# Cross-attention with tanh-bounded scores and a three-cycle coupled feed-forward update

A Trainium2 kernel in raw Bass, and a series of changes to it. Each change is traced through the code, then its result is given.

The kernel walks over batches in attention slots, the engines handling different batches in one slot, and after every eight batches an ffn slot runs three coupling cycles on two chunks of four batches. Sync loads and stores, gpsimd normalises, the tensor engine does matmuls and transposes into eight PSUM banks, the scalar engine applies tanh, exp and gelu, and the vector engine does statistics, copies, division and updates. All order between engines comes from counting semaphores, and the `Waits` object leaves out a wait whose count its engine has already awaited. On the tensor engine `read_by` records which count means that a bank has been read, and `claim` waits for that count before the next write. `X_BANK` (bank 7) is shared by the attention features, the projection and the normalised features.

## The inputs

The reference program's inputs, by name, type and shape:

~~~text
x: float32 [64, 256, 256]
ctx_1024: float32 [64, 120, 256]
mask_Bx1xS2_bk0: bool [64, 1, 120]
L0_xattn_W_out: float32 [256, 256]
L0_xattn_scale: float32 []
L0_xattn_log_C: float32 []
L0_ffn_cn_w1: float32 [256, 256]
L0_ffn_cn_b1: float32 [256]
L0_ffn_cn_w2: float32 [256, 128]
L0_ffn_cn_b2: float32 [128]
L0_ffn_cn_w3: float32 [128, 64]
L0_ffn_cn_b3: float32 [64]
L0_ffn_cn_w4: float32 [64, 1]
L0_ffn_cn_b4: float32 [1]
L0_ffn_gc_w1: float32 [256, 128]
L0_ffn_gc_b1: float32 [128]
L0_ffn_gc_w2: float32 [128, 64]
L0_ffn_gc_b2: float32 [64]
L0_ffn_gc_w3: float32 [64, 1]
L0_ffn_gc_b3: float32 [1]
L0_ffn_adaptive_range: float32 [1]
~~~

## The kernel

This version passes the check below.

~~~python
from contextlib import ExitStack
import concourse.bass as bass
from concourse import mybir
ALU = mybir.AluOpType
ACT = mybir.ActivationFunctionType
AX = mybir.AxisListType
F32 = mybir.dt.float32
F16 = mybir.dt.float16
U8 = mybir.dt.uint8
P = 128
EPS = 1e-5
MASKED = -1e30
EXP_ROOM = 64.0
Q_SCALE = 256.0
K_SCALE = 256.0
TINY = 1e-30
class Waits:
    def __init__(self, eng):
        self.eng, self.seen = eng, {}
    def __call__(self, sem, n):
        if n > self.seen.get(sem.name, 0):
            self.eng.wait_ge(sem, n)
            self.seen[sem.name] = n
def xattn_ffn_kernel(nc, x, ctx, mask, W_out, scale, log_C,
                     cn_w1, cn_b1, cn_w2, cn_b2, cn_w3, cn_b3, cn_w4, cn_b4,
                     gc_w1, gc_b1, gc_w2, gc_b2, gc_w3, gc_b3, adaptive_range, out):
    NB, S, E = x.shape
    KEYS = ctx.shape[1]
    H, DH = 16, 16
    TT = S // P
    EK = E // P
    PAIRS = H // 2
    HG = 4
    NG = H // HG
    SLOT = 2 * DH
    M2, M3 = cn_w2.shape[1], cn_w3.shape[1]
    G1, G2 = gc_w1.shape[1], gc_w2.shape[1]
    GROUP = 8
    CB = 4
    CT = CB * S
    HALF = CT // 2
    CYCLES = 3
    NORM_LAG = 3
    LAG = 4
    XR = 16
    NLOAD = 4
    BANK = 512
    NGROUPS = NB // GROUP
    with ExitStack() as stack:
        def sb(name, shape, dt=F32):
            return stack.enter_context(nc.sbuf_tensor(name, shape, dt))
        def sem(name):
            return stack.enter_context(nc.semaphore(name))
        ident = sb("ident", [P, P])
        ident16 = sb("ident16", [P, P], F16)
        ones = sb("ones", [P, P])
        wo_in = sb("wo_in", [P, EK, E])
        wo_t = sb("wo_t", [P, EK, E])
        w1 = sb("w1", [P, EK, E])
        w2 = sb("w2", [P, EK, M2])
        w3 = sb("w3", [P, M3])
        w4col = sb("w4col", [P, 1])
        w4rep = sb("w4rep", [P, 2, P])
        g1 = sb("g1", [P, EK, G1])
        g2 = sb("g2", [P, G2])
        g3col = sb("g3col", [P, 1])
        g3rep = sb("g3rep", [P, P])
        b1 = sb("b1", [P, EK])
        b2 = sb("b2", [P, 1])
        b3 = sb("b3", [P, 1])
        gb1 = sb("gb1", [P, 1])
        gb2 = sb("gb2", [P, 1])
        scal = sb("scal", [P, 8])
        half_b4 = sb("half_b4", [P, 1])
        half_gb3 = sb("half_gb3", [P, 1])
        sign = sb("sign", [P, 1])
        sign_ar = sb("sign_ar", [P, 1])
        cs_tok = sb("cs_tok", [P, 1])
        cs_glob = sb("cs_glob", [P, 1])
        cs_base = sb("cs_base", [P, 1])
        clip = sb("clip", [P, 1])
        shift = sb("shift", [P, 1])
        u_scale = sb("u_scale", [P, 1])
        mask_u8 = sb("mask_u8", [NB, KEYS], U8)
        mask_f = sb("mask_f", [NB, KEYS])
        exp_bias = sb("exp_bias", [KEYS, NB])
        xy = sb("xy", [P, XR, TT * E])
        cbuf = sb("cbuf", [KEYS, NLOAD, E])
        va = sb("va", [KEYS, 3, H, SLOT])
        stats1 = sb("stats1", [P, TT, 6])
        mv1 = sb("mv1", [P, 2, TT, 2])
        rstd1 = sb("rstd1", [P, 2, TT])
        var1 = sb("var1", [P, TT])
        var2 = sb("var2", [P, TT])
        neg_mean1 = sb("neg_mean1", [P, TT])
        neg_mean2 = sb("neg_mean2", [P, TT])
        minus_half = sb("minus_half", [P, TT])
        q_hat = sb("q_hat", [P, TT, E])
        q_hl = sb("q_hl", [P, 2, TT, PAIRS, 2, 2, 2 * DH], F16)
        k_max = sb("k_max", [KEYS, 1])
        k_amax = sb("k_amax", [KEYS, 1])
        k_inv = sb("k_inv", [KEYS, 1])
        t_scale = sb("t_scale", [KEYS, 4, 1])
        k_hat = sb("k_hat", [KEYS, E])
        kz = sb("kz", [KEYS, 2, H, 2, 2, 2 * DH], F16)
        q_st = sb("q_st", [P, 2, PAIRS, S], F16)
        k_st = sb("k_st", [P, 2, H, KEYS], F16)
        probs = sb("probs", [KEYS, 2, H, S])
        o_t = sb("o_t", [P, 2, NG, S])
        inv_sum = sb("inv_sum", [P, TT, H])
        o_tok = sb("o_tok", [P, TT, E])
        of_t = sb("of_t", [P, EK, S])
        stats2 = sb("stats2", [P, TT, 6])
        mv2 = sb("mv2", [P, TT, 2])
        rstd2 = sb("rstd2", [P, TT])
        f_hat = sb("f_hat", [P, TT, E])
        f_t = sb("f_t", [P, EK, GROUP * S])
        f_sum = sb("f_sum", [P, EK, GROUP])
        h1 = sb("h1", [P, 2, EK, CT])
        h2 = sb("h2", [P, 2, CT])
        h3 = sb("h3", [P, 2, HALF])
        coup = sb("coup", [P, 2, CT])
        move = sb("move", [P, EK, CT])
        gh1 = sb("gh1", [P, GROUP])
        gh2 = sb("gh2", [P, GROUP])
        gth = sb("gth", [P, GROUP])
        cs_batch = sb("cs_batch", [P, GROUP])
        ps = stack.enter_context(nc.psum_tensor("ps", [P, 8, BANK], F32))
        ps_flat = ps[:].rearrange("p b n -> p (b n)")
        SCORE_BANKS = ((0, 1), (2, 3))
        PV_BANKS = (4, 5)
        TR_BANK = 6
        X_BANK = 7
        L3_BANKS = (6, 5)
        L4_BANKS = (6, 4)
        def banks(first, n=1):
            return ps_flat[:, first * BANK:(first + n) * BANK]
        s_w = sem("s_w")
        s_mask = sem("s_mask")
        s_ldx = [sem(f"s_ldx{n}") for n in range(NLOAD)]
        s_ldc = [sem(f"s_ldc{n}") for n in range(NLOAD)]
        s_st = [sem(f"s_st{n}") for n in range(XR)]
        s_pool0, s_vec0, s_act0, s_pe0 = sem("s_pool0"), sem("s_vec0"), sem("s_act0"), sem("s_pe0")
        s_va = sem("s_va")
        s_stats = sem("s_stats")
        s_mv = sem("s_mv")
        s_var, s_var2 = sem("s_var"), sem("s_var2")
        s_mean, s_mean2 = sem("s_mean"), sem("s_mean2")
        s_rstd = sem("s_rstd")
        s_qhat = sem("s_qhat")
        s_qhi = sem("s_qhi")
        s_qlo = sem("s_qlo")
        s_qhl, s_kz = sem("s_qhl"), sem("s_kz")
        s_kmax, s_kamax, s_kinv = sem("s_kmax"), sem("s_kamax"), sem("s_kinv")
        s_tsc = sem("s_tsc")
        s_khat, s_khi, s_klo = sem("s_khat"), sem("s_khi"), sem("s_klo")
        s_qtr, s_ktr = sem("s_qtr"), sem("s_ktr")
        s_qst, s_kst = sem("s_qst"), sem("s_kst")
        s_score = sem("s_score")
        s_tanh = sem("s_tanh")
        s_exp = sem("s_exp")
        s_pv = sem("s_pv")
        s_ot = sem("s_ot")
        s_otr = sem("s_otr")
        s_inv = sem("s_inv")
        s_otok = sem("s_otok")
        s_oftr = sem("s_oftr")
        s_oft = sem("s_oft")
        s_proj = sem("s_proj")
        s_y = sem("s_y")
        s_stats2, s_mv2, s_rstd2, s_fhat = sem("s_stats2"), sem("s_mv2"), sem("s_rstd2"), sem("s_fhat")
        s_ftr = sem("s_ftr")
        s_ft = sem("s_ft")
        s_l1 = sem("s_l1")
        s_h1 = sem("s_h1")
        s_l2 = sem("s_l2")
        s_h2 = sem("s_h2")
        s_l3, s_h3 = sem("s_l3"), sem("s_h3")
        s_l4, s_th = sem("s_l4"), sem("s_th")
        s_coup = sem("s_coup")
        s_move = sem("s_move")
        s_upd = sem("s_upd")
        s_glob, s_gact, s_gcs = sem("s_glob"), sem("s_gact"), sem("s_gcs")
        s_back = sem("s_back")
        s_res = sem("s_res")
        n_weights = 0
        block = stack.enter_context(nc.Block())
        def col(ap):
            return ap.rearrange("(p a) -> p a", a=1)
        weight_loads = [
            (wo_in[:], W_out.rearrange("(k p) f -> p k f", p=P)),
            (w1[:], cn_w1.rearrange("(k p) f -> p k f", p=P)),
            (w2[:], cn_w2.rearrange("(k p) f -> p k f", p=P)),
            (w3[:], cn_w3),
            (w4col[0:M3, :], cn_w4), (w4col[M3:P, :], cn_w4),
            (g1[:], gc_w1.rearrange("(k p) f -> p k f", p=P)),
            (g2[:], gc_w2),
            (g3col[0:G2, :], gc_w3),
            (b1[:, 0:1], col(cn_b1[0:P])), (b1[:, 1:2], col(cn_b1[P:E])),
            (b2[:], col(cn_b2)),
            (b3[0:M3, :], col(cn_b3)), (b3[M3:P, :], col(cn_b3)),
            (gb1[:], col(gc_b1)),
            (gb2[0:G2, :], col(gc_b2)),
        ]
        for n, one in enumerate((scale, log_C, cn_b4, gc_b3, adaptive_range)):
            weight_loads.append((scal[:, n:n + 1], one.partition_broadcast(P)))
        n_weights = 16 * len(weight_loads)
        def slots():
            for i in range(-2, NB + LAG + 1):
                yield "attention", i
                done = i - LAG
                if done >= 0 and (done + 1) % GROUP == 0:
                    yield "ffn", done // GROUP
        def passes(g):
            n = g * CYCLES * 2
            for cyc in range(CYCLES):
                yield cyc, n + 2 * cyc, n + 2 * cyc + 1
        @block.sync
        def _(eng):
            wait = Waits(eng)
            eng.dma_start(mask_u8[:], mask.rearrange("b a k -> b (a k)")).then_inc(s_mask, 16)
            def load(b):
                if b >= XR:
                    wait(s_st[b % XR], 16 * (b // XR))
                if b >= NLOAD:
                    wait(s_stats, 2 * (b - NLOAD + 1))
                eng.dma_start(xy[:, b % XR, :], x[b].rearrange("(p t) e -> p (t e)", t=TT)) \
                   .then_inc(s_ldx[b % NLOAD], 16)
                if b >= NLOAD:
                    wait(s_khat, b - NLOAD + 1)
                    wait(s_va, b - NLOAD + 1)
                eng.dma_start(cbuf[:, b % NLOAD, :], ctx[b]).then_inc(s_ldc[b % NLOAD], 16)
            def store(b):
                wait(s_res, b + 1)
                eng.dma_start(out[b].rearrange("(p t) e -> p (t e)", t=TT), xy[:, b % XR, :]) \
                   .then_inc(s_st[b % XR], 16)
            late = []
            for kind, i in slots():
                if kind != "attention":
                    late = list(range(i * GROUP, (i + 1) * GROUP))
                    continue
                for b in late[:2]:
                    store(b)
                late = late[2:]
                if i == -2:
                    load(0)
                    load(1)
                    for dst, src in weight_loads:
                        eng.dma_start(dst, src).then_inc(s_w, 16)
                    load(2)
                elif 0 <= i + 4 < NB and i >= -1:
                    load(i + 4)
            for b in late:
                store(b)
            for n in range(XR):
                eng.wait_ge(s_st[n], 16 * (NB // XR))
        @block.gpsimd
        def _(eng):
            wait = Waits(eng)
            eng.memset(ident[:], 0.0).then_inc(s_pool0, 1)
            eng.memset(sign[:], 1.0).then_inc(s_pool0, 1)
            eng.wait_ge(s_pool0, 2)
            eng.affine_select(out=ident[:], in_=ident[:], compare_op=ALU.not_equal, fill=1.0, base=0,
                              pattern=[[-1, P]], channel_multiplier=1).then_inc(s_pool0, 1)
            eng.affine_select(out=sign[:], in_=sign[:], compare_op=ALU.is_ge, fill=-1.0, base=P // 2 - 1,
                              pattern=[[0, 1]], channel_multiplier=-1).then_inc(s_pool0, 1)
            eng.memset(ones[:], 1.0).then_inc(s_pool0, 1)
            eng.memset(va[:], 1.0).then_inc(s_pool0, 1)
            eng.memset(kz[:], 0.0).then_inc(s_pool0, 1)
            eng.memset(minus_half[:], -0.5).then_inc(s_pool0, 1)
            wait(s_pool0, 8)
            def prepare(b):
                wait(s_mv, 2 * (b + 1))
                if b >= 2:
                    wait(s_qhat, 2 * (b - 1))
                wait(s_rstd, b)
                eng.tensor_scalar(var1[:], mv1[:, b % 2, :, 1], EPS, None, ALU.add).then_inc(s_var, 1)
                wait(s_qhat, 2 * b)
                eng.tensor_scalar(neg_mean1[:], mv1[:, b % 2, :, 0], -1.0, None, ALU.mult).then_inc(s_mean, 1)
                wait(s_var, b + 1)
                eng.tensor_tensor(rstd1[:, b % 2, :], var1[:], minus_half[:], ALU.pow).then_inc(s_rstd, 1)
                wait(s_ldc[b % NLOAD], 16 * (b // NLOAD + 1))
                if b >= 3:
                    wait(s_pv, 2 * (b - 2))
                eng.tensor_scalar(va[:, b % 3, :, 0:DH], cbuf[:, b % NLOAD, :].rearrange("k (h d) -> k h d", d=DH),
                                  1.0, None, ALU.mult).then_inc(s_va, 1)
            def query_hat(b):
                wait(s_rstd, b + 1)
                wait(s_mean, b + 1)
                wait(s_qlo, b)
                for t in range(TT):
                    eng.tensor_scalar(q_hat[:, t, :], xy[:, b % XR, t * E:(t + 1) * E],
                                      neg_mean1[:, t:t + 1], rstd1[:, b % 2, t:t + 1],
                                      ALU.add, ALU.mult).then_inc(s_qhat, 1)
            def key_hat(b):
                wait(s_kinv, b + 1)
                wait(s_klo, b)
                eng.tensor_scalar(k_hat[:], cbuf[:, b % NLOAD, :], k_inv[:, 0:1], K_SCALE, ALU.mult, ALU.mult) \
                   .then_inc(s_khat, 1)
            def norm_2(b):
                wait(s_mv2, 2 * (b + 1))
                wait(s_fhat, 2 * b)
                eng.tensor_scalar(var2[:], mv2[:, :, 1], EPS, None, ALU.add).then_inc(s_var2, 1)
                eng.tensor_scalar(neg_mean2[:], mv2[:, :, 0], -1.0, None, ALU.mult).then_inc(s_mean2, 1)
                wait(s_var2, b + 1)
                eng.tensor_tensor(rstd2[:], var2[:], minus_half[:], ALU.pow).then_inc(s_rstd2, 1)
                wait(s_rstd2, b + 1)
                wait(s_mean2, b + 1)
                wait(s_ftr, b)
                for t in range(TT):
                    eng.tensor_scalar(f_hat[:, t, :], xy[:, b % XR, t * E:(t + 1) * E],
                                      neg_mean2[:, t:t + 1], rstd2[:, t:t + 1], ALU.add, ALU.mult).then_inc(s_fhat, 1)
            for kind, i in slots():
                if kind != "attention":
                    continue
                if 0 <= i - NORM_LAG < NB:
                    norm_2(i - NORM_LAG)
                if i + 2 < NB:
                    prepare(i + 2)
                    query_hat(i + 2)
                    key_hat(i + 2)
        @block.vector
        def _(eng):
            wait = Waits(eng)
            wait(s_pool0, 8)
            eng.tensor_copy(ident16[:], ident[:]).then_inc(s_vec0, 1)
            wait(s_mask, 16)
            eng.tensor_copy(mask_f[:], mask_u8[:]).then_inc(s_vec0, 1)
            def constants():
                wait(s_w, n_weights)
                eng.memset(w4rep[:], 0.0).then_inc(s_vec0, 1)
                eng.tensor_scalar(half_b4[:], scal[:, 2:3], 0.5, None, ALU.mult).then_inc(s_vec0, 1)
                eng.tensor_scalar(half_gb3[:], scal[:, 3:4], 0.5, None, ALU.mult).then_inc(s_vec0, 1)
                eng.tensor_scalar(sign_ar[:], scal[:, 4:5], sign[:, 0:1], None, ALU.mult).then_inc(s_vec0, 1)
                eng.tensor_scalar(cs_base[:], sign[:], 0.1, None, ALU.mult).then_inc(s_vec0, 1)
                eng.tensor_scalar(u_scale[:], scal[:, 0:1], 1.0 / (Q_SCALE * K_SCALE * DH ** 0.5), None, ALU.mult) \
                   .then_inc(s_vec0, 1)
                eng.tensor_scalar(g3rep[0:G2, :], ones[0:G2, :], g3col[0:G2, 0:1], None, ALU.mult).then_inc(s_vec0, 1)
                wait(s_vec0, 9)
                eng.tensor_scalar(w4rep[0:M3, 0, :], ones[0:M3, :], w4col[0:M3, 0:1], None, ALU.mult).then_inc(s_vec0, 1)
                eng.tensor_scalar(w4rep[M3:P, 1, :], ones[M3:P, :], w4col[M3:P, 0:1], None, ALU.mult).then_inc(s_vec0, 1)
                eng.tensor_scalar(cs_tok[:], sign_ar[:], 0.3, None, ALU.mult).then_inc(s_vec0, 1)
                eng.tensor_scalar(cs_glob[:], sign_ar[:], 0.7, None, ALU.mult).then_inc(s_vec0, 1)
                wait(s_act0, 1)
                eng.tensor_scalar(shift[:], clip[:], -EXP_ROOM, 0.0, ALU.add, ALU.max).then_inc(s_vec0, 1)
                wait(s_pe0, 2)
                eng.tensor_copy(wo_t[:].rearrange("p k e -> p (k e)"), banks(X_BANK)).then_inc(s_vec0, 1)
                wait(s_vec0, 15)
                eng.tensor_scalar(exp_bias[:], banks(TR_BANK)[0:KEYS, 0:NB], MASKED, shift[0:KEYS, 0:1],
                                  ALU.mult, ALU.subtract).then_inc(s_vec0, 1)
            def stats(b):
                wait(s_ldx[b % NLOAD], 16 * (b // NLOAD + 1))
                for t in range(TT):
                    wait(s_mv, 2 * b)
                    eng.bn_stats(stats1[:, t, :], xy[:, b % XR, t * E:(t + 1) * E]).then_inc(s_stats, 1)
                if b >= 2:
                    wait(s_rstd, b - 1)
                    wait(s_mean, b - 1)
                for t in range(TT):
                    wait(s_stats, 2 * b + t + 1)
                    eng.bn_aggr(mv1[:, b % 2, t, :], stats1[:, t, :]).then_inc(s_mv, 1)
            def key_max(b):
                wait(s_ldc[b % NLOAD], 16 * (b // NLOAD + 1))
                wait(s_kamax, b)
                eng.tensor_reduce(k_max[:], cbuf[:, b % NLOAD, :], AX.X, ALU.max, apply_absolute_value=True) \
                   .then_inc(s_kmax, 1)
            def key_scale(b):
                wait(s_kmax, b + 1)
                wait(s_tsc, b)
                eng.tensor_scalar(k_amax[:], k_max[:], TINY, None, ALU.max).then_inc(s_kamax, 1)
            def key_inverse(b):
                wait(s_kamax, b + 1)
                wait(s_khat, b)
                eng.reciprocal(k_inv[:], k_amax[:]).then_inc(s_kinv, 1)
                if b >= 4:
                    wait(s_tanh, NG * (b - 3))
                eng.tensor_scalar(t_scale[:, b % 4, :], k_amax[:], u_scale[0:KEYS, 0:1], 1.0, ALU.mult, ALU.mult) \
                   .then_inc(s_tsc, 1)
            HEAD = 4 * 2 * DH
            def kz_heads(b, part):
                z = kz[:, b % 2, 0, part, 0, :]
                return bass.AP(z.tensor, z.offset, [list(z.ap[0]), [2 * HEAD, PAIRS], [HEAD + DH, 2], [1, DH]])
            def key_high(b):
                wait(s_khat, b + 1)
                if b >= 2:
                    wait(s_ktr, 2 * (b - 1))
                eng.tensor_copy(kz_heads(b, 0), k_hat[:].rearrange("k (p j d) -> k p j d", j=2, d=DH)) \
                   .then_inc(s_khi, 1)
            def key_low(b):
                wait(s_khi, b + 1)
                eng.tensor_tensor(kz_heads(b, 1), k_hat[:].rearrange("k (p j d) -> k p j d", j=2, d=DH),
                                  kz_heads(b, 0), ALU.subtract).then_inc(s_klo, 1)
            def key_twice(b):
                wait(s_klo, b + 1)
                eng.tensor_copy(kz[:, b % 2, :, :, 1, :], kz[:, b % 2, :, :, 0, :]).then_inc(s_kz, 1)
            q_pairs = q_hat[:].rearrange("p t (a d) -> p (t a) d", d=2 * DH)
            def q_part(b, part):
                return q_hl[:, b % 2].rearrange("p t a r h d -> p (t a) r h d")[:, :, 0, part, :]
            def query_high(b):
                wait(s_qhat, 2 * (b + 1))
                if b >= 2:
                    wait(s_qtr, 2 * (b - 1))
                eng.tensor_scalar(q_part(b, 0), q_pairs, Q_SCALE, None, ALU.mult).then_inc(s_qhi, 1)
            def query_low(b):
                wait(s_qhi, b + 1)
                eng.scalar_tensor_tensor(q_part(b, 1), q_pairs, Q_SCALE, q_part(b, 0),
                                         ALU.mult, ALU.subtract).then_inc(s_qlo, 1)
            def query_twice(b):
                wait(s_qlo, b + 1)
                both = q_hl[:, b % 2].rearrange("p t a r h d -> p (t a) r (h d)")
                eng.tensor_copy(both[:, :, 1, :], both[:, :, 0, :]).then_inc(s_qhl, 1)
            def q_stack(b, t):
                wait(s_qtr, 2 * b + t + 1)
                if b >= 2:
                    wait(s_score, NG * (b - 1))
                eng.tensor_copy(q_st[:, b % 2, :, t * P:(t + 1) * P],
                                banks(TR_BANK).bitcast(F16).rearrange("p (a q) -> p a q", q=P)).then_inc(s_qst, 1)
            def k_stack(b, n):
                wait(s_ktr, 2 * b + n + 1)
                if b >= 2:
                    wait(s_score, NG * (b - 1))
                eng.tensor_copy(k_st[:, b % 2, n * PAIRS:(n + 1) * PAIRS, :],
                                banks(TR_BANK).bitcast(F16)[:, 0:PAIRS * KEYS].rearrange("p (a q) -> p a q", q=KEYS)) \
                   .then_inc(s_kst, 1)
            def divide(b):
                for t in range(TT):
                    heads = banks(PV_BANKS[t]).rearrange("p (h s) -> p h s", s=SLOT)
                    wait(s_otr, 2 * b + t + 1)
                    wait(s_otok, 2 * (b - 1) + t + 1)
                    eng.reciprocal(inv_sum[:, t, :], heads[:, :, DH]).then_inc(s_inv, 1)
                for t in range(TT):
                    heads = banks(PV_BANKS[t]).rearrange("p (h s) -> p h s", s=SLOT)
                    wait(s_inv, 2 * b + t + 1)
                    wait(s_oftr, b)
                    eng.tensor_tensor(o_tok[:, t, :].rearrange("p (h d) -> p h d", d=DH), heads[:, :, 0:DH],
                                      inv_sum[:, t, :].unsqueeze(2).to_broadcast([P, H, DH]), ALU.mult) \
                       .then_inc(s_otok, 1)
            def attn_features(b):
                wait(s_oftr, b + 1)
                wait(s_proj, b)
                eng.tensor_copy(of_t[:].rearrange("p k q -> p (k q)"), banks(X_BANK)).then_inc(s_oft, 1)
            def residual(b):
                wait(s_proj, b + 1)
                eng.tensor_tensor(xy[:, b % XR, :], xy[:, b % XR, :], banks(X_BANK), ALU.add).then_inc(s_y, 1)
            def stats_2(b):
                wait(s_y, b + 1)
                wait(s_mv2, 2 * b)
                for t in range(TT):
                    eng.bn_stats(stats2[:, t, :], xy[:, b % XR, t * E:(t + 1) * E]).then_inc(s_stats2, 1)
                wait(s_rstd2, b)
                wait(s_mean2, b)
                for t in range(TT):
                    wait(s_stats2, 2 * b + t + 1)
                    eng.bn_aggr(mv2[:, t, :], stats2[:, t, :]).then_inc(s_mv2, 1)
            def update(g, chunk, n):
                wait(s_gcs, g + 1)
                for half in range(2):
                    turn = 2 * n + half
                    wait(s_th, turn + 1)
                    for b in range(half * CB // 2, (half + 1) * CB // 2):
                        c = coup[:, chunk, b * S:(b + 1) * S]
                        eng.tensor_scalar(c, c, cs_tok[:, 0:1], cs_batch[:, chunk * CB + b:chunk * CB + b + 1],
                                          ALU.mult, ALU.add).then_inc(s_coup, 1)
                    wait(s_coup, (turn + 1) * CB // 2)
                    if turn >= 2:
                        wait(s_upd, EK * (turn - 1))
                    tok = slice(chunk * CT + half * HALF, chunk * CT + (half + 1) * HALF)
                    here = slice(half * HALF, (half + 1) * HALF)
                    for k in range(EK):
                        eng.tensor_tensor(move[:, k, here], f_t[:, 1 - k, tok], coup[:, chunk, here], ALU.mult) \
                           .then_inc(s_move, 1)
                    for k in range(EK):
                        wait(s_move, EK * (turn + 1))
                        eng.tensor_tensor(f_t[:, k, tok], f_t[:, k, tok], move[:, k, here],
                                          (ALU.add, ALU.subtract)[k]).then_inc(s_upd, 1)
            def results(b):
                wait(s_back, b + 1)
                eng.tensor_tensor(xy[:, b % XR, :], xy[:, b % XR, :], banks(PV_BANKS[b % 2]), ALU.add) \
                   .then_inc(s_res, 1)
            late = []
            for kind, i in slots():
                if kind == "attention":
                    new, nxt, old, last = i + 2, i + 1, i - 2, i - NORM_LAG
                    fresh, ahead, past, normed = new < NB, 0 <= nxt < NB, 0 <= old < NB, 0 <= last < NB
                    if normed:
                        residual(last)
                        stats_2(last)
                    for b in late[:2]:
                        results(b)
                    late = late[2:]
                    if ahead:
                        q_stack(nxt, 0)
                    if past:
                        divide(old)
                    if fresh:
                        stats(new)
                    if i == -2:
                        constants()
                    if ahead:
                        q_stack(nxt, 1)
                    if fresh:
                        key_max(new)
                        key_scale(new)
                        key_inverse(new)
                    if ahead:
                        k_stack(nxt, 0)
                    if past:
                        attn_features(old)
                    if fresh:
                        query_high(new)
                        key_high(new)
                    if ahead:
                        k_stack(nxt, 1)
                    if fresh:
                        query_low(new)
                        key_low(new)
                        query_twice(new)
                        key_twice(new)
                else:
                    for cyc, na, nb in passes(i):
                        if cyc == 0:
                            wait(s_gact, 3 * (i + 1))
                            eng.tensor_scalar(cs_batch[:], gth[:], cs_glob[:, 0:1], cs_base[:, 0:1],
                                              ALU.mult, ALU.add).then_inc(s_gcs, 1)
                            wait(s_gcs, i + 1)
                        update(i, 0, na)
                        update(i, 1, nb)
                    late = list(range(i * GROUP, (i + 1) * GROUP))
            for b in late:
                results(b)
        @block.scalar
        def _(eng):
            wait = Waits(eng)
            wait(s_w, n_weights)
            eng.activation(clip[:], scal[:, 1:2], ACT.Exp).then_inc(s_act0, 1)
            def tanh(b, n):
                wait(s_score, NG * b + n + 1)
                wait(s_tsc, b + 1)
                if b >= 2:
                    wait(s_pv, 2 * (b - 2) + n // 2 + 1)
                first = SCORE_BANKS[n % 2][0]
                eng.activation(probs[:, b % 2, n * HG:(n + 1) * HG, :].rearrange("k h q -> k (h q)"),
                               banks(first, 2)[0:KEYS, :], ACT.Tanh, scale=t_scale[:, b % 4, :]).then_inc(s_tanh, 1)
            def exp(b, n):
                wait(s_tanh, NG * b + 2 * n + 2)
                p = probs[:, b % 2, 2 * n * HG:2 * (n + 1) * HG, :].rearrange("k h q -> k (h q)")
                eng.activation(p, p, ACT.Exp, scale=clip[0:KEYS, 0:1], bias=exp_bias[:, b:b + 1]).then_inc(s_exp, 1)
            def attn_out(b, n):
                wait(s_pv, 2 * b + n + 1)
                if b >= 2:
                    wait(s_otr, 2 * (b - 1))
                eng.activation(o_t[:, b % 2, 2 * n:2 * n + 2, :].rearrange("p c q -> p (c q)"),
                               banks(PV_BANKS[n]), ACT.Copy).then_inc(s_ot, 1)
            def features(b):
                wait(s_ftr, b + 1)
                if b >= GROUP:
                    g = b // GROUP
                    wait(s_back, b - GROUP + 1)
                    wait(s_glob, 3 * g)
                at = b % GROUP
                for k in range(EK):
                    eng.activation(f_t[:, k, at * S:(at + 1) * S], banks(X_BANK)[:, k * S:(k + 1) * S],
                                   ACT.Identity, accum_out=f_sum[:, k, at:at + 1]).then_inc(s_ft, 1)
            def gelu1(n, chunk):
                if n >= 2:
                    wait(s_l2, 2 * (n - 1))
                for m in range(EK):
                    wait(s_l1, 2 * n + m + 1)
                    eng.activation(h1[:, chunk, m, :], banks(SCORE_BANKS[m][0], 2), ACT.Gelu, bias=b1[:, m:m + 1]) \
                       .then_inc(s_h1, 1)
            def gelu2(n, chunk, half):
                wait(s_l2, 2 * n + half + 1)
                if n >= 2:
                    wait(s_l3, n - 1)
                eng.activation(h2[:, chunk, half * HALF:(half + 1) * HALF], banks(PV_BANKS[half]), ACT.Gelu,
                               bias=b2[:, 0:1]).then_inc(s_h2, 1)
            def gelu3(n, chunk):
                wait(s_l3, n + 1)
                if n >= 2:
                    wait(s_l4, 2 * (n - 1))
                eng.activation(h3[:, chunk, :], banks(L3_BANKS[chunk]), ACT.Gelu, bias=b3[:, 0:1]).then_inc(s_h3, 1)
            def token_tanh(n, chunk, half):
                wait(s_l4, 2 * n + half + 1)
                if n >= 2:
                    wait(s_move, EK * (2 * (n - 2) + half + 1))
                eng.activation(coup[:, chunk, half * HALF:(half + 1) * HALF], banks(L4_BANKS[half]), ACT.Tanh,
                               scale=0.5, bias=half_b4[:, 0:1]).then_inc(s_th, 1)
            wait(s_vec0, 16)
            for kind, i in slots():
                if kind == "attention":
                    on, past = 0 <= i < NB, 0 <= i - 1 < NB
                    if on:
                        tanh(i, 0)
                        tanh(i, 1)
                        exp(i, 0)
                    if 0 <= i - LAG < NB:
                        features(i - LAG)
                    if past:
                        attn_out(i - 1, 1)
                    if on:
                        tanh(i, 2)
                        tanh(i, 3)
                        exp(i, 1)
                        attn_out(i, 0)
                else:
                    glob = banks(TR_BANK)
                    for cyc, na, nb in passes(i):
                        gelu1(na, 0)
                        if cyc == 0:
                            wait(s_glob, 3 * i + 1)
                            eng.activation(gh1[:], glob[:, 0:GROUP], ACT.Gelu, bias=gb1[:, 0:1], scale=1.0 / S) \
                               .then_inc(s_gact, 1)
                        gelu1(nb, 1)
                        if cyc == 0:
                            wait(s_glob, 3 * i + 2)
                            eng.activation(gh2[0:G2, :], glob[0:G2, GROUP:2 * GROUP], ACT.Gelu, bias=gb2[0:G2, 0:1]) \
                               .then_inc(s_gact, 1)
                        gelu2(na, 0, 0)
                        gelu2(na, 0, 1)
                        if cyc == 0:
                            wait(s_glob, 3 * i + 3)
                            if i:
                                wait(s_gcs, i)
                            eng.activation(gth[:], glob[:, 2 * GROUP:3 * GROUP], ACT.Tanh, scale=0.5,
                                           bias=half_gb3[:, 0:1]).then_inc(s_gact, 1)
                        gelu2(nb, 1, 0)
                        gelu3(na, 0)
                        gelu2(nb, 1, 1)
                        token_tanh(na, 0, 0)
                        token_tanh(na, 0, 1)
                        gelu3(nb, 1)
                        token_tanh(nb, 1, 0)
                        token_tanh(nb, 1, 1)
        @block.tensor
        def _(eng):
            wait = Waits(eng)
            reader = {}
            def claim(*which):
                for bank in which:
                    if bank in reader:
                        wait(*reader[bank])
            def read_by(s, n, *which):
                for bank in which:
                    reader[bank] = (s, n)
            wait(s_pool0, 4)
            wait(s_w, n_weights)
            for k in range(EK):
                for m in range(EK):
                    last = eng.transpose(banks(X_BANK)[:, k * E + m * P:k * E + (m + 1) * P],
                                         wo_in[:, m, k * P:(k + 1) * P], ident[:])
            last.then_inc(s_pe0, 1)
            wait(s_vec0, 2)
            eng.transpose(banks(TR_BANK)[0:KEYS, 0:NB], mask_f[:], ident[0:NB, 0:NB]).then_inc(s_pe0, 1)
            read_by(s_vec0, 16, X_BANK, TR_BANK)
            def query_stack(b, t):
                wait(s_qhl, b + 1)
                claim(TR_BANK)
                dst = banks(TR_BANK).bitcast(F16)
                for pair in range(PAIRS):
                    last = eng.transpose(dst[:, pair * P:(pair + 1) * P],
                                         q_hl[:, b % 2, t, pair].rearrange("p r h d -> p (r h d)"), ident16[:])
                last.then_inc(s_qtr, 1)
                read_by(s_qst, 2 * b + t + 1, TR_BANK)
            def key_stack(b, n):
                wait(s_kz, b + 1)
                claim(TR_BANK)
                dst = banks(TR_BANK).bitcast(F16)
                for j in range(PAIRS):
                    last = eng.transpose(dst[:, j * KEYS:(j + 1) * KEYS],
                                         kz[:, b % 2, n * PAIRS + j].rearrange("k h r d -> k (h r d)"),
                                         ident16[0:KEYS, 0:KEYS])
                last.then_inc(s_ktr, 1)
                read_by(s_kst, 2 * b + n + 1, TR_BANK)
            def scores(b, n):
                wait(s_qst, 2 * (b + 1))
                wait(s_kst, 2 * b + n // 2 + 1)
                pair_of_banks = SCORE_BANKS[n % 2]
                claim(*pair_of_banks)
                for j in range(HG):
                    h = n * HG + j
                    last = eng.matmul(banks(pair_of_banks[0], 2)[0:KEYS, j * S:(j + 1) * S],
                                      k_st[:, b % 2, h, :], q_st[:, b % 2, h // 2, :], start=True, stop=True)
                last.then_inc(s_score, 1)
                read_by(s_tanh, NG * b + n + 1, *pair_of_banks)
            def weighted_values(b, n):
                wait(s_exp, 2 * b + n + 1)
                wait(s_va, b + 1)
                claim(PV_BANKS[n])
                for c in (2 * n, 2 * n + 1):
                    for j in range(HG):
                        h = c * HG + j
                        last = eng.matmul(banks(PV_BANKS[n])[j * SLOT:(j + 1) * SLOT, (c % 2) * S:(c % 2 + 1) * S],
                                          va[:, b % 3, h, :], probs[:, b % 2, h, :], start=True, stop=True,
                                          tile_position=(0, j * SLOT))
                last.then_inc(s_pv, 1)
                read_by(s_ot, 2 * b + n + 1, PV_BANKS[n])
            def attn_to_tokens(b):
                wait(s_ot, 2 * (b + 1))
                for t in range(TT):
                    claim(PV_BANKS[t])
                    for c in range(NG):
                        last = eng.transpose(banks(PV_BANKS[t])[:, c * P:(c + 1) * P],
                                             o_t[:, b % 2, c, t * P:(t + 1) * P], ident[:])
                    last.then_inc(s_otr, 1)
                    read_by(s_otok, 2 * b + t + 1, PV_BANKS[t])
            def attn_to_features(b):
                wait(s_otok, 2 * (b + 1))
                claim(X_BANK)
                for k in range(EK):
                    for t in range(TT):
                        last = eng.transpose(banks(X_BANK)[:, k * S + t * P:k * S + (t + 1) * P],
                                             o_tok[:, t, k * P:(k + 1) * P], ident[:])
                last.then_inc(s_oftr, 1)
                read_by(s_oft, b + 1, X_BANK)
            def project(b):
                wait(s_oft, b + 1)
                claim(X_BANK)
                for t in range(TT):
                    for k in range(EK):
                        last = eng.matmul(banks(X_BANK)[:, t * E:(t + 1) * E], of_t[:, k, t * P:(t + 1) * P],
                                          wo_t[:, k, :], start=(k == 0), stop=(k == EK - 1))
                last.then_inc(s_proj, 1)
                read_by(s_y, b + 1, X_BANK)
            def norm_to_features(b):
                wait(s_fhat, 2 * (b + 1))
                claim(X_BANK)
                for k in range(EK):
                    for t in range(TT):
                        last = eng.transpose(banks(X_BANK)[:, k * S + t * P:k * S + (t + 1) * P],
                                             f_hat[:, t, k * P:(k + 1) * P], ident[:])
                last.then_inc(s_ftr, 1)
                read_by(s_ft, 2 * (b + 1), X_BANK)
            def layer1(g, n, chunk):
                if n < 2 * CYCLES * g + 2:
                    wait(s_ft, 2 * (g * GROUP + (chunk + 1) * CB))
                for m in range(EK):
                    claim(*SCORE_BANKS[m])
                for half in range(2):
                    if n >= 2 * CYCLES * g + 2:
                        wait(s_upd, EK * (2 * (n - 2) + half + 1))
                    tok = chunk * CT + half * HALF
                    for m in range(EK):
                        for k in range(EK):
                            last = eng.matmul(banks(SCORE_BANKS[m][half]), w1[:, k, m * P:(m + 1) * P],
                                              f_t[:, k, tok:tok + HALF], start=(k == 0), stop=(k == EK - 1))
                        if half:
                            last.then_inc(s_l1, 1)
                for m in range(EK):
                    read_by(s_h1, 2 * n + m + 1, *SCORE_BANKS[m])
            def layer2(n, chunk, half):
                wait(s_h1, 2 * (n + 1))
                claim(PV_BANKS[half])
                for k in range(EK):
                    last = eng.matmul(banks(PV_BANKS[half]), w2[:, k, :], h1[:, chunk, k, half * HALF:(half + 1) * HALF],
                                      start=(k == 0), stop=(k == EK - 1))
                last.then_inc(s_l2, 1)
                read_by(s_h2, 2 * n + half + 1, PV_BANKS[half])
            def layer3(n, chunk):
                wait(s_h2, 2 * (n + 1))
                claim(L3_BANKS[chunk])
                for half in range(2):
                    last = eng.matmul(banks(L3_BANKS[chunk])[half * M3:(half + 1) * M3, :], w3[:],
                                      h2[:, chunk, half * HALF:(half + 1) * HALF], start=True, stop=True,
                                      tile_position=(0, half * M3))
                last.then_inc(s_l3, 1)
                read_by(s_h3, n + 1, L3_BANKS[chunk])
            def layer4(n, chunk):
                wait(s_h3, n + 1)
                for half in range(2):
                    claim(L4_BANKS[half])
                    eng.matmul(banks(L4_BANKS[half]), w4rep[:, half, :], h3[:, chunk, :], start=True, stop=True) \
                       .then_inc(s_l4, 1)
                    read_by(s_th, 2 * n + half + 1, L4_BANKS[half])
            def global_net(g, layer):
                dst = banks(TR_BANK)
                if layer == 0:
                    wait(s_ft, 2 * (g + 1) * GROUP)
                    claim(TR_BANK)
                    for k in range(EK):
                        last = eng.matmul(dst[:, 0:GROUP], g1[:, k, :], f_sum[:, k, :], start=(k == 0), stop=(k == EK - 1))
                else:
                    wait(s_gact, 3 * g + layer)
                    if layer == 1:
                        last = eng.matmul(dst[0:G2, GROUP:2 * GROUP], g2[:], gh1[:], start=True, stop=True)
                    else:
                        last = eng.matmul(dst[:, 2 * GROUP:3 * GROUP], g3rep[0:G2, :], gh2[0:G2, :],
                                          start=True, stop=True)
                last.then_inc(s_glob, 1)
                read_by(s_gact, 3 * g + layer + 1, TR_BANK)
            def to_tokens(b, n):
                wait(s_upd, EK * (2 * n + (b % CB) // (CB // 2) + 1))
                bank, at = PV_BANKS[b % 2], b % GROUP
                claim(bank)
                for t in range(TT):
                    for k in range(EK):
                        last = eng.transpose(banks(bank)[:, t * E + k * P:t * E + (k + 1) * P],
                                             f_t[:, k, at * S + t * P:at * S + (t + 1) * P], ident[:])
                last.then_inc(s_back, 1)
                read_by(s_res, b + 1, bank)
            late = []
            for kind, i in slots():
                if kind == "attention":
                    nxt, done, old = i + 1, i - 1, i - 2
                    on, ahead, past, older = 0 <= i < NB, 0 <= nxt < NB, 0 <= done < NB, 0 <= old < NB
                    if on:
                        scores(i, 0)
                        scores(i, 1)
                    for b, n in late[:2]:
                        to_tokens(b, n)
                    late = late[2:]
                    if ahead:
                        query_stack(nxt, 0)
                    if 0 <= i - LAG < NB:
                        norm_to_features(i - LAG)
                    if older:
                        attn_to_tokens(old)
                    if ahead:
                        query_stack(nxt, 1)
                    if past:
                        weighted_values(done, 1)
                    if on:
                        scores(i, 2)
                        scores(i, 3)
                    if ahead:
                        key_stack(nxt, 0)
                    if older:
                        attn_to_features(old)
                    if on:
                        weighted_values(i, 0)
                    if ahead:
                        key_stack(nxt, 1)
                    if older:
                        project(old)
                else:
                    for cyc, na, nb in passes(i):
                        layer1(i, na, 0)
                        if cyc == 0:
                            global_net(i, 0)
                        layer1(i, nb, 1)
                        if cyc == 0:
                            global_net(i, 1)
                        layer2(na, 0, 0)
                        layer2(na, 0, 1)
                        if cyc == 0:
                            global_net(i, 2)
                        layer2(nb, 1, 0)
                        layer3(na, 0)
                        layer2(nb, 1, 1)
                        layer4(na, 0)
                        layer3(nb, 1)
                        layer4(nb, 1)
                    first = i * GROUP
                    late = [(first + k, na if k < CB else nb) for k in range(GROUP)]
            for b, n in late:
                to_tokens(b, n)
_INS = ['x', 'ctx_1024', 'mask_Bx1xS2_bk0', 'L0_xattn_W_out', 'L0_xattn_scale', 'L0_xattn_log_C',
        'L0_ffn_cn_w1', 'L0_ffn_cn_b1', 'L0_ffn_cn_w2', 'L0_ffn_cn_b2', 'L0_ffn_cn_w3', 'L0_ffn_cn_b3',
        'L0_ffn_cn_w4', 'L0_ffn_cn_b4', 'L0_ffn_gc_w1', 'L0_ffn_gc_b1', 'L0_ffn_gc_w2', 'L0_ffn_gc_b2',
        'L0_ffn_gc_w3', 'L0_ffn_gc_b3', 'L0_ffn_adaptive_range']
def kernel(**inputs):
    import numpy as _np
    import concourse.bacc as _bacc
    from concourse import mybir as _mybir
    from concourse.bass_utils import run_bass_kernel_spmd as _run
    nc = _bacc.Bacc("TRN2", target_bir_lowering=False, num_devices=1)
    arrays, args = {}, []
    for name in _INS:
        a = _np.ascontiguousarray(inputs[name])
        a = a.reshape(a.shape or (1,))
        arrays[f"in_{name}_dram"] = a
        args.append(nc.dram_tensor(f"in_{name}_dram", a.shape, _mybir.dt.from_np(a.dtype), kind="ExternalInput").ap())
    shape = tuple(inputs['x'].shape)
    args.append(nc.dram_tensor("out_0_dram", shape, _mybir.dt.float32, kind="ExternalOutput").ap())
    xattn_ffn_kernel(nc, *args)
    r = _run(nc, [arrays], core_ids=[0])
    return r.results[0]["out_0_dram"]
~~~

## The check

Each version is built for the chip and then run in the instruction-level simulator with its race detector on. The run must end, and the outputs must be finite and agree with the reference within bounds. A version can fail by a data race (a PSUM bank conflict among them), a semaphore race, a deadlock, NaN or inf, wrong values, a read of memory that it has not written, or a refusal by the build. The simulator fills memory that was never written with NaN and refuses most reads of bytes that still belong to an earlier tile.

## Change 1, to the kernel above

This one passes the check and is taken as given; a later change starts from it.

~~~diff
--- before.py
+++ after.py
@@ -40,8 +40,7 @@
     CT = CB * S
     HALF = CT // 2
     CYCLES = 3
-    NORM_LAG = 3
-    LAG = 4
+    LAG = 3
     XR = 16
     NLOAD = 4
     BANK = 512
@@ -230,28 +229,21 @@
                     wait(s_khat, b - NLOAD + 1)
                     wait(s_va, b - NLOAD + 1)
                 eng.dma_start(cbuf[:, b % NLOAD, :], ctx[b]).then_inc(s_ldc[b % NLOAD], 16)
-            def store(b):
-                wait(s_res, b + 1)
-                eng.dma_start(out[b].rearrange("(p t) e -> p (t e)", t=TT), xy[:, b % XR, :]) \
-                   .then_inc(s_st[b % XR], 16)
-            late = []
             for kind, i in slots():
-                if kind != "attention":
-                    late = list(range(i * GROUP, (i + 1) * GROUP))
-                    continue
-                for b in late[:2]:
-                    store(b)
-                late = late[2:]
-                if i == -2:
-                    load(0)
-                    load(1)
-                    for dst, src in weight_loads:
-                        eng.dma_start(dst, src).then_inc(s_w, 16)
-                    load(2)
-                elif 0 <= i + 4 < NB and i >= -1:
-                    load(i + 4)
-            for b in late:
-                store(b)
+                if kind == "attention":
+                    if i == -2:
+                        load(0)
+                        load(1)
+                        for dst, src in weight_loads:
+                            eng.dma_start(dst, src).then_inc(s_w, 16)
+                        load(2)
+                    elif 0 <= i + 4 < NB and i >= -1:
+                        load(i + 4)
+                else:
+                    for b in range(i * GROUP, (i + 1) * GROUP):
+                        wait(s_res, b + 1)
+                        eng.dma_start(out[b].rearrange("(p t) e -> p (t e)", t=TT), xy[:, b % XR, :]) \
+                           .then_inc(s_st[b % XR], 16)
             for n in range(XR):
                 eng.wait_ge(s_st[n], 16 * (NB // XR))
         @block.gpsimd
@@ -313,8 +305,8 @@
             for kind, i in slots():
                 if kind != "attention":
                     continue
-                if 0 <= i - NORM_LAG < NB:
-                    norm_2(i - NORM_LAG)
+                if 0 <= i - LAG < NB:
+                    norm_2(i - LAG)
                 if i + 2 < NB:
                     prepare(i + 2)
                     query_hat(i + 2)
@@ -480,14 +472,14 @@
             late = []
             for kind, i in slots():
                 if kind == "attention":
-                    new, nxt, old, last = i + 2, i + 1, i - 2, i - NORM_LAG
+                    new, nxt, old, last = i + 2, i + 1, i - 2, i - LAG
                     fresh, ahead, past, normed = new < NB, 0 <= nxt < NB, 0 <= old < NB, 0 <= last < NB
+                    for b in late:
+                        results(b)
+                    late = []
                     if normed:
                         residual(last)
                         stats_2(last)
-                    for b in late[:2]:
-                        results(b)
-                    late = late[2:]
                     if ahead:
                         q_stack(nxt, 0)
                     if past:
@@ -525,7 +517,9 @@
                             wait(s_gcs, i + 1)
                         update(i, 0, na)
                         update(i, 1, nb)
-                    late = list(range(i * GROUP, (i + 1) * GROUP))
+                    for b in range(i * GROUP, i * GROUP + CB):
+                        results(b)
+                    late = list(range(i * GROUP + CB, (i + 1) * GROUP))
             for b in late:
                 results(b)
         @block.scalar
@@ -555,7 +549,7 @@
                 wait(s_ftr, b + 1)
                 if b >= GROUP:
                     g = b // GROUP
-                    wait(s_back, b - GROUP + 1)
+                    wait(s_back, g * GROUP)
                     wait(s_glob, 3 * g)
                 at = b % GROUP
                 for k in range(EK):
@@ -593,8 +587,6 @@
                         tanh(i, 0)
                         tanh(i, 1)
                         exp(i, 0)
-                    if 0 <= i - LAG < NB:
-                        features(i - LAG)
                     if past:
                         attn_out(i - 1, 1)
                     if on:
@@ -602,6 +594,8 @@
                         tanh(i, 3)
                         exp(i, 1)
                         attn_out(i, 0)
+                    if 0 <= i - LAG < NB:
+                        features(i - LAG)
                 else:
                     glob = banks(TR_BANK)
                     for cyc, na, nb in passes(i):
@@ -788,7 +782,7 @@
                 last.then_inc(s_glob, 1)
                 read_by(s_gact, 3 * g + layer + 1, TR_BANK)
             def to_tokens(b, n):
-                wait(s_upd, EK * (2 * n + (b % CB) // (CB // 2) + 1))
+                wait(s_upd, EK * 2 * (n + 1))
                 bank, at = PV_BANKS[b % 2], b % GROUP
                 claim(bank)
                 for t in range(TT):
@@ -805,13 +799,11 @@
                     if on:
                         scores(i, 0)
                         scores(i, 1)
-                    for b, n in late[:2]:
+                    for b, n in late:
                         to_tokens(b, n)
-                    late = late[2:]
+                    late = []
                     if ahead:
                         query_stack(nxt, 0)
-                    if 0 <= i - LAG < NB:
-                        norm_to_features(i - LAG)
                     if older:
                         attn_to_tokens(old)
                     if ahead:
@@ -825,6 +817,8 @@
                         key_stack(nxt, 0)
                     if older:
                         attn_to_features(old)
+                    if 0 <= i - LAG < NB:
+                        norm_to_features(i - LAG)
                     if on:
                         weighted_values(i, 0)
                     if ahead:
@@ -850,7 +844,9 @@
                         layer3(nb, 1)
                         layer4(nb, 1)
                     first = i * GROUP
-                    late = [(first + k, na if k < CB else nb) for k in range(GROUP)]
+                    for b in range(first, first + CB):
+                        to_tokens(b, na)
+                    late = [(b, nb) for b in range(first + CB, first + GROUP)]
             for b, n in late:
                 to_tokens(b, n)
 _INS = ['x', 'ctx_1024', 'mask_Bx1xS2_bk0', 'L0_xattn_W_out', 'L0_xattn_scale', 'L0_xattn_log_C',
~~~

## Change 2, on top of change 1

~~~diff
--- before.py
+++ after.py
@@ -91,8 +91,6 @@
         rstd1 = sb("rstd1", [P, 2, TT])
         var1 = sb("var1", [P, TT])
         var2 = sb("var2", [P, TT])
-        neg_mean1 = sb("neg_mean1", [P, TT])
-        neg_mean2 = sb("neg_mean2", [P, TT])
         minus_half = sb("minus_half", [P, TT])
         q_hat = sb("q_hat", [P, TT, E])
         q_hl = sb("q_hl", [P, 2, TT, PAIRS, 2, 2, 2 * DH], F16)
@@ -144,7 +142,6 @@
         s_stats = sem("s_stats")
         s_mv = sem("s_mv")
         s_var, s_var2 = sem("s_var"), sem("s_var2")
-        s_mean, s_mean2 = sem("s_mean"), sem("s_mean2")
         s_rstd = sem("s_rstd")
         s_qhat = sem("s_qhat")
         s_qhi = sem("s_qhi")
@@ -267,8 +264,6 @@
                     wait(s_qhat, 2 * (b - 1))
                 wait(s_rstd, b)
                 eng.tensor_scalar(var1[:], mv1[:, b % 2, :, 1], EPS, None, ALU.add).then_inc(s_var, 1)
-                wait(s_qhat, 2 * b)
-                eng.tensor_scalar(neg_mean1[:], mv1[:, b % 2, :, 0], -1.0, None, ALU.mult).then_inc(s_mean, 1)
                 wait(s_var, b + 1)
                 eng.tensor_tensor(rstd1[:, b % 2, :], var1[:], minus_half[:], ALU.pow).then_inc(s_rstd, 1)
                 wait(s_ldc[b % NLOAD], 16 * (b // NLOAD + 1))
@@ -278,12 +273,11 @@
                                   1.0, None, ALU.mult).then_inc(s_va, 1)
             def query_hat(b):
                 wait(s_rstd, b + 1)
-                wait(s_mean, b + 1)
                 wait(s_qlo, b)
                 for t in range(TT):
                     eng.tensor_scalar(q_hat[:, t, :], xy[:, b % XR, t * E:(t + 1) * E],
-                                      neg_mean1[:, t:t + 1], rstd1[:, b % 2, t:t + 1],
-                                      ALU.add, ALU.mult).then_inc(s_qhat, 1)
+                                      mv1[:, b % 2, t, 0:1], rstd1[:, b % 2, t:t + 1],
+                                      ALU.subtract, ALU.mult).then_inc(s_qhat, 1)
             def key_hat(b):
                 wait(s_kinv, b + 1)
                 wait(s_klo, b)
@@ -293,15 +287,13 @@
                 wait(s_mv2, 2 * (b + 1))
                 wait(s_fhat, 2 * b)
                 eng.tensor_scalar(var2[:], mv2[:, :, 1], EPS, None, ALU.add).then_inc(s_var2, 1)
-                eng.tensor_scalar(neg_mean2[:], mv2[:, :, 0], -1.0, None, ALU.mult).then_inc(s_mean2, 1)
                 wait(s_var2, b + 1)
                 eng.tensor_tensor(rstd2[:], var2[:], minus_half[:], ALU.pow).then_inc(s_rstd2, 1)
                 wait(s_rstd2, b + 1)
-                wait(s_mean2, b + 1)
                 wait(s_ftr, b)
                 for t in range(TT):
                     eng.tensor_scalar(f_hat[:, t, :], xy[:, b % XR, t * E:(t + 1) * E],
-                                      neg_mean2[:, t:t + 1], rstd2[:, t:t + 1], ALU.add, ALU.mult).then_inc(s_fhat, 1)
+                                      mv2[:, t, 0:1], rstd2[:, t:t + 1], ALU.subtract, ALU.mult).then_inc(s_fhat, 1)
             for kind, i in slots():
                 if kind != "attention":
                     continue
@@ -347,7 +339,7 @@
                     eng.bn_stats(stats1[:, t, :], xy[:, b % XR, t * E:(t + 1) * E]).then_inc(s_stats, 1)
                 if b >= 2:
                     wait(s_rstd, b - 1)
-                    wait(s_mean, b - 1)
+                    wait(s_qhat, 2 * (b - 1))
                 for t in range(TT):
                     wait(s_stats, 2 * b + t + 1)
                     eng.bn_aggr(mv1[:, b % 2, t, :], stats1[:, t, :]).then_inc(s_mv, 1)
@@ -440,7 +432,7 @@
                 for t in range(TT):
                     eng.bn_stats(stats2[:, t, :], xy[:, b % XR, t * E:(t + 1) * E]).then_inc(s_stats2, 1)
                 wait(s_rstd2, b)
-                wait(s_mean2, b)
+                wait(s_fhat, 2 * b)
                 for t in range(TT):
                     wait(s_stats2, 2 * b + t + 1)
                     eng.bn_aggr(mv2[:, t, :], stats2[:, t, :]).then_inc(s_mv2, 1)
~~~

The change removes `neg_mean1`, `neg_mean2` and their semaphores, so that `query_hat` and `norm_2` subtract the means straight from `mv1` and `mv2`, with `bn_aggr` now waiting on `s_qhat` and `s_fhat`. Two things are to be checked: whether those counts cover the last read of each `mv1` and `mv2` slot before its rewrite, and whether the new vector waits form no cycle with gpsimd.

`stats(b)` rewrites slot `b % 2` of `mv1`, last filled for batch b-2. That batch is read by the add into `var1`, whose completion the `rstd1` instruction awaited, and by the two instructions of `query_hat(b-2)`, which bring `s_qhat` to 2(b-1). `bn_aggr` waits for `s_rstd` at b-1 and `s_qhat` at 2(b-1), so every reader has finished. `mv2` has one slot; `stats_2(b)` waits for `s_rstd2` at b and `s_fhat` at 2b, which covers the variance read and both mean reads of `norm_2(b-1)`. In the other direction gpsimd waits for `s_mv` and `s_mv2` at 2(b+1) before it uses a mean.

The vector queue has already awaited `s_qhat` at 2b in `query_high(b-1)`, one slot before `stats(b)`, so `Waits` emits nothing for the new line. `stats_2(b)` follows `residual(b)`, which needs `project(b)`. In that tensor slot `norm_to_features(b-1)` comes earlier and waits for `s_fhat` at 2b. The count is thus reached before the vector engine asks for it, and neither wait can close a cycle.

Verdict: it passes the check.

Result: the version passed the check.

## Change 3, to the kernel above

~~~diff
--- before.py
+++ after.py
@@ -286,12 +286,11 @@
                                   1.0, None, ALU.mult).then_inc(s_va, 1)
             def query_hat(b):
                 wait(s_rstd, b + 1)
-                wait(s_mean, b + 1)
                 wait(s_qlo, b)
                 for t in range(TT):
                     eng.tensor_scalar(q_hat[:, t, :], xy[:, b % XR, t * E:(t + 1) * E],
-                                      neg_mean1[:, t:t + 1], rstd1[:, b % 2, t:t + 1],
-                                      ALU.add, ALU.mult).then_inc(s_qhat, 1)
+                                      mv1[:, b % 2, t, 0:1], rstd1[:, b % 2, t:t + 1],
+                                      ALU.subtract, ALU.mult).then_inc(s_qhat, 1)
             def key_hat(b):
                 wait(s_kinv, b + 1)
                 wait(s_klo, b)
~~~

The change makes `query_hat` subtract the mean directly from `mv1` and drops its `s_mean` wait, while `prepare` still writes `neg_mean1` and `stats` keeps its waits on `s_rstd` and `s_mean`. Two things are to be checked: whether `query_hat` has finished reading an `mv1` slot before `bn_aggr` rewrites it two batches later, and whether `query_hat` remains ordered after the `bn_aggr` that fills its slot.

`query_hat(b-2)` brings `s_qhat` to 2(b-1). In `stats(b)` the waits on gpsimd counts before `bn_aggr` are `s_rstd` and `s_mean` at b-1, and neither counts those reads. One slot earlier on the same vector queue, however, `query_high(b-1)` executes `wait(s_qhat, 2 * (b + 1))`, which for its batch is 2b. That exceeds 2(b-1), so both reads of the old slot are finished before `bn_aggr` rewrites it.

`prepare(b)` opens with `wait(s_mv, 2 * (b + 1))`, the completion of both `bn_aggr` instructions, and it precedes `query_hat(b)` in the gpsimd queue. The kept `wait(s_rstd, b + 1)` covers the other scalar. The mean is therefore in `mv1` without any count of `s_mean`.

`neg_mean1` is now written and never read. Its successive writes keep their order, because `prepare(b)` still executes `wait(s_qhat, 2 * b)` before it writes, a count that `query_hat(b-1)` reaches behind the previous write in the gpsimd queue. `s_mean` still rises by one per batch, so the wait in `stats` is met and still covers the mean read in `prepare`.

Verdict: it passes the check.

Result: the version passed the check.

## Change 4, on top of change 2

~~~diff
--- before.py
+++ after.py
@@ -564,7 +564,7 @@
                 wait(s_l3, n + 1)
                 if n >= 2:
                     wait(s_l4, 2 * (n - 1))
-                eng.activation(h3[:, chunk, :], banks(L3_BANKS[chunk]), ACT.Gelu, bias=b3[:, 0:1]).then_inc(s_h3, 1)
+                eng.activation(h3[:, chunk, :], banks(X_BANK), ACT.Gelu, bias=b3[:, 0:1]).then_inc(s_h3, 1)
             def token_tanh(n, chunk, half):
                 wait(s_l4, 2 * n + half + 1)
                 if n >= 2:
~~~

The change makes `gelu3` take its input from `X_BANK` instead of `L3_BANKS[chunk]`, leaving `layer3` and its bank bookkeeping as they were. Two things are to be checked: whether `X_BANK` holds the output of `layer3` for that chunk when `gelu3` reads it, and whether the `s_l3` and `s_h3` waits order that read against every tensor-engine write to `X_BANK`.

`layer3` writes `banks(L3_BANKS[chunk])`, bank 6 for chunk 0 and bank 5 for chunk 1; no line of the ffn slot writes bank 7. The ffn slot g follows attention slot 8g+10, whose last write to `X_BANK` is `project(8g+8)`. In the last group, where that batch does not exist, it is `norm_to_features(NB-1)`. Either fills all 512 columns, so `gelu3` reads finite numbers that are not the sums of `layer3`. All six calls in a group read the same contents, so `h3` is the same for both chunks and all three cycles.

`gelu3` waits for `s_l3` at n+1, and `layer3` is issued behind those writes; the Trainium skill, page "TensorE: Matmul & The Clock Gate", says that matmuls complete in program order. `layer4` waits for `s_h3` at n+1, so the tensor engine cannot refill bank 7 before the read ends. `residual(8g+8)` follows updates that wait for `s_th`, behind `layer4`. The read is ordered, but `coup` no longer depends on the matmuls of layers 1 to 3, and `f_t` and the output carry wrong values.

Verdict: it gives wrong values.

Result: the version gave wrong values.

~~~text
output 0 (64, 256, 256): relative error 8.699e-02 (under 2e-2 is asked for); farthest at (55, 140, 218): -3.2949986457824707 for -5.099190711975098
~~~
